# A change to a kernel

A Trainium2 kernel in Tile. Each change is traced through the code before it is run; then its result is given, and at the end why.

## The inputs

From the reference program:

~~~python
kernel_name = 'mk_gnn_resnorm_d1_gnn_r8_62d724'
~~~

The reference program's inputs, by name, type and shape:

~~~text
x: float32 [8192, 256]
src: int32 [131072]
dst: int32 [131072]
edge_attr_64: float32 [131072, 64]
L0_gnn_w_e: float32 [64, 256]
L0_gnn_b_e: float32 [256]
L0_gnn_w1: float32 [256, 256]
L0_gnn_b1: float32 [256]
L0_gnn_w2: float32 [256, 256]
L0_gnn_b2: float32 [256]
L0_gnn_bn1_g: float32 [256]
L0_gnn_bn1_b: float32 [256]
L0_gnn_in_w: float32 [768, 256]
L0_gnn_in_b: float32 [768]
L0_gnn_out_w: float32 [256, 256]
L0_gnn_out_b: float32 [256]
L0_gnn_bn2_g: float32 [256]
L0_gnn_bn2_b: float32 [256]
L0_gnn_m_w1: float32 [256, 512]
L0_gnn_m_b1: float32 [512]
L0_gnn_m_w2: float32 [512, 256]
L0_gnn_m_b2: float32 [256]
L0_gnn_bn3_g: float32 [256]
L0_gnn_bn3_b: float32 [256]
~~~

## The kernel

This version passes the check below.

~~~python
from contextlib import ExitStack
import concourse.bass as bass
import concourse.tile as tile
from concourse import mybir
from concourse.bass import ds
from concourse.masks import make_identity
from concourse._compat import with_exitstack
FP = mybir.dt.float32
I32 = mybir.dt.int32
AF = mybir.ActivationFunctionType
ALU = mybir.AluOpType
AX = mybir.AxisListType
PSUM = bass.MemoryType.PSUM
DRAM = bass.MemoryType.DRAM
PE = mybir.EngineType.PE
P = 128
N, C, E, ED, H, NPG = 8192, 256, 131072, 64, 4, 32
DH = C // H
KC = C // P
BE = 1024
NB = E // BE
NH = 4
WN = P // NH
TJ = BE // NH // P
TB = NH * TJ
NPB = N // NB
WB = 3 * NPB
CH = 512
NCH = N // CH
BPC = NB // NCH
TN = CH // P
GT = P // NPG
NX = 8
ND = 2
AGG_ROWS = N + 2 * P
TE = 8
RS = 1.0 / (1.0 + 1e-5) ** 0.5
LN_EPS = 1e-5
VECS = ["b1", "b2", "bn1_g", "bn1_b", "in_b", "out_b", "bn2_g", "bn2_b", "m_b1", "m_b2", "bn3_g", "bn3_b"]
@with_exitstack
def gnn_kernel(ctx: ExitStack, tc: tile.TileContext, x, src, dst, edge_attr, w, out):
    nc = tc.nc
    const = ctx.enter_context(tc.tile_pool(name="const", bufs=1))
    dram = ctx.enter_context(tc.tile_pool(name="dram", bufs=1, space=DRAM))
    srcd = const.tile([P, ND * NH, TJ], I32, name="srcd")
    nc.sync.dma_start(srcd, src[0 : ND * BE].rearrange("(g p j) -> p g j", p=P, j=TJ))
    ident = const.tile([P, P], FP, name="ident")
    make_identity(nc, ident)
    iota_n = const.tile([P, WB], FP, name="iota_n")
    nc.gpsimd.iota(iota_n, pattern=[[1, WB]], base=0, channel_multiplier=0, allow_small_or_imprecise_dtypes=True)
    iota_p = const.tile([P, 1], FP, name="iota_p")
    nc.gpsimd.iota(iota_p, pattern=[[0, 1]], base=0, channel_multiplier=1, allow_small_or_imprecise_dtypes=True)
    eps_t = const.tile([P, 1], FP, name="eps_t")
    nc.vector.memset(eps_t, LN_EPS)
    xb = dram.tile([N, C], FP, name="xb")
    agg = dram.tile([AGG_ROWS, C], FP, name="agg")
    srci = const.tile([P, NB, TB], I32, name="srci")
    rel = const.tile([P, NB, TB], FP, name="rel")
    wrow = const.tile([P, NB], FP, name="wrow")
    width = const.tile([1, 1], I32, name="width")
    we = const.tile([P, C], FP, name="we")
    be = const.tile([P, C], FP, name="be")
    w1 = const.tile([P, KC, C], FP, name="w1")
    w2 = const.tile([P, KC, C], FP, name="w2")
    mw1 = const.tile([P, KC, 2 * C], FP, name="mw1")
    mw2 = const.tile([P, 2 * KC, C], FP, name="mw2")
    inT = const.tile([P, KC, 3 * C], FP, name="inT")
    outT = const.tile([P, KC, C], FP, name="outT")
    nrows = sum(w[v].shape[0] // P for v in VECS)
    vec = const.tile([P, nrows], FP, name="vec")
    col = {}
    r = 0
    for v in VECS:
        n = w[v].shape[0] // P
        col[v] = (r, n)
        r += n
    def v_(name, i=0, n=1):
        return vec[:, col[name][0] + i : col[name][0] + i + n]
    bd = const.tile([P, TN, H, GT, NPG], FP, name="bd")
    s1 = const.tile([P, KC], FP, name="s1")
    s2 = const.tile([P, KC], FP, name="s2")
    s3 = const.tile([P, KC], FP, name="s3")
    s12 = const.tile([P, KC], FP, name="s12")
    cA = const.tile([P, KC], FP, name="cA")
    c3 = const.tile([P, KC], FP, name="c3")
    fast = ExitStack()
    epool = fast.enter_context(tc.tile_pool(name="edge", bufs=1))
    npool = fast.enter_context(tc.tile_pool(name="node", bufs=1))
    xs_of = {}
    def gather(b):
        xs = epool.tile([P, NH, TJ, C], FP, name="xs", tag="xs", bufs=5)
        for h in range(NH):
            for j in range(TJ):
                idx = srcd[:, b * NH + h, j : j + 1] if b < ND else srci[:, b, h * TJ + j : h * TJ + j + 1]
                nc.gpsimd.indirect_dma_start(
                    out=xs[:, h, j, :],
                    out_offset=None,
                    in_=x if b < NX else xb[:, :],
                    in_offset=bass.IndirectOffsetOnAxis(ap=idx, axis=0),
                )
        xs_of[b] = xs
    ea_of = {}
    def load_edges(b):
        ea = epool.tile([P, NH, TJ * ED], FP, name="ea", tag="ea", bufs=4)
        nc.sync.dma_start(
            ea, edge_attr[b * BE : (b + 1) * BE, :].rearrange("(h p j) d -> p h (j d)", h=NH, j=TJ)
        )
        ea_of[b] = ea
    gather(0)
    load_edges(0)
    gather(1)
    with tc.tile_pool(name="setup", bufs=1) as sp, tc.tile_pool(name="setup_ps", bufs=4, space=PSUM) as sps:
        srci_r = sp.tile([P, BE], I32, name="srci_r", tag="list", bufs=3)
        dsti_r = sp.tile([P, BE], I32, name="dsti_r", tag="list", bufs=3)
        nc.sync.dma_start(srci_r, src.rearrange("(s e) -> s e", s=NB))
        nc.sync.dma_start(dsti_r, dst.rearrange("(s e) -> s e", s=NB))
        nc.scalar.dma_start(be, w["b_e"][None, :].to_broadcast([P, C]))
        for h in range(2):
            nc.scalar.dma_start(we[h * ED : (h + 1) * ED, :], w["w_e"])
        in_r = sp.tile([P, 3 * KC, C], FP, name="in_r")
        out_r = sp.tile([P, KC, C], FP, name="out_r")
        nc.scalar.dma_start(in_r, w["in_w"].rearrange("(o p) c -> p o c", p=P))
        vec_r = sp.tile([nrows, P], FP, name="vec_r")
        for v in VECS:
            r, n = col[v]
            nc.scalar.dma_start(vec_r[r : r + n, :], w[v].rearrange("(r p) -> r p", p=P))
        nc.scalar.dma_start(out_r, w["out_w"].rearrange("(o p) c -> p o c", p=P))
        nc.scalar.dma_start(w1, w["w1"].rearrange("(k p) m -> p k m", p=P))
        nc.scalar.dma_start(w2, w["w2"].rearrange("(k p) m -> p k m", p=P))
        nc.scalar.dma_start(mw1, w["m_w1"].rearrange("(k p) m -> p k m", p=P))
        nc.scalar.dma_start(mw2, w["m_w2"].rearrange("(k p) m -> p k m", p=P))
        load_edges(1)
        srcf = sp.tile([P, NH, P, TJ], FP, name="srcf", tag="list", bufs=3)
        nc.vector.tensor_copy(srcf.rearrange("s h p j -> s (h p j)"), srci_r)
        dstf = sp.tile([P, NH, P, TJ], FP, name="dstf", tag="list", bufs=3)
        nc.vector.tensor_copy(dstf.rearrange("s h p j -> s (h p j)"), dsti_r)
        for h in range(NH):
            ps = sps.tile([P, TJ, NB], FP, name="ps", tag="ps")
            for j in range(TJ):
                nc.tensor.transpose(ps[:, j, :], srcf[:, h, :, j], ident)
            nc.vector.tensor_copy(srci[:, :, h * TJ : (h + 1) * TJ].rearrange("p s j -> p j s"), ps)
        dst3 = dstf.rearrange("s h p j -> s h (p j)")
        lo = sp.tile([P, NH], FP, name="lo")
        hi = sp.tile([P, NH], FP, name="hi")
        nc.vector.tensor_reduce(lo, dst3, AX.X, ALU.min)
        nc.vector.tensor_reduce(hi, dst3, AX.X, ALU.max)
        nc.vector.tensor_sub(dst3, dst3, lo[:, :, None].to_broadcast([P, NH, BE // NH]))
        for h in range(NH):
            ps = sps.tile([P, TJ, NB], FP, name="ps", tag="ps")
            for j in range(TJ):
                nc.tensor.transpose(ps[:, j, :], dstf[:, h, :, j], ident)
            nc.vector.tensor_copy(rel[:, :, h * TJ : (h + 1) * TJ].rearrange("p s j -> p j s"), ps)
        base = sp.tile([P, 1], FP, name="base")
        nc.vector.tensor_scalar(base, iota_p, float(NPB), float(-NPB), ALU.mult, ALU.add)
        over = sp.tile([P, 3, NH], FP, name="over")
        nc.vector.tensor_sub(over[:, 0, :], hi, lo)
        nc.vector.tensor_scalar(over[:, 0, :], over[:, 0, :], float(WN - 1), None, ALU.subtract)
        nc.vector.tensor_scalar(lo, lo, base, None, ALU.subtract)
        nc.vector.tensor_scalar(over[:, 1, :], lo, -1.0, None, ALU.mult)
        nc.vector.tensor_scalar(over[:, 2, :], hi, base, float(WB - 1), ALU.subtract, ALU.subtract)
        worst = sp.tile([P, 1], FP, name="worst")
        nc.vector.tensor_reduce(worst, over.rearrange("p a h -> p (a h)"), AX.X, ALU.max)
        lo2 = sp.tile([P, NH, WN], FP, name="lo2")
        nc.vector.tensor_copy(lo2, lo[:, :, None].to_broadcast([P, NH, WN]))
        iota_w = sp.tile([P, 1], FP, name="iota_w")
        nc.vector.tensor_copy(iota_w, iota_p)
        for h in range(1, NH):
            step = sp.tile([P, 1], FP, name="step", tag="step", bufs=2)
            nc.vector.tensor_scalar(step, iota_p, float(h * WN), float(-WN), ALU.is_ge, ALU.mult)
            nc.vector.tensor_add(iota_w, iota_w, step)
        ps = sps.tile([P, 2, NB], FP, name="ps", tag="ps")
        nc.tensor.transpose(ps[:, 0, :], lo2.rearrange("p h n -> p (h n)"), ident)
        nc.tensor.transpose(ps[:, 1, :], worst.to_broadcast([P, P]), ident)
        nc.vector.tensor_scalar(wrow, ps[:, 0, :], iota_w, None, ALU.add)
        widthf = sp.tile([1, 1], FP, name="widthf")
        nc.vector.tensor_reduce(widthf, ps[0:1, 1, :], AX.X, ALU.max)
        nc.vector.tensor_scalar(widthf, widthf, 0.0, None, ALU.max)
        nc.vector.tensor_copy(width, widthf)
        nc.vector.memset(bd, 0.0)
        for rows, cols, no in ((in_r, inT, 3 * KC), (out_r, outT, KC)):
            for o in range(no):
                ps = sps.tile([P, KC, P], FP, name="ps", tag="ps")
                for k in range(KC):
                    nc.tensor.transpose(ps[:, k, :], rows[:, o, k * P : (k + 1) * P], ident)
                nc.scalar.copy(cols[:, :, o * P : (o + 1) * P], ps)
        ps = sps.tile([P, nrows], FP, name="ps", tag="ps")
        nc.tensor.transpose(ps, vec_r, ident[:nrows, :nrows])
        nc.vector.tensor_copy(vec, ps)
        for s, g in ((s1, "bn1_g"), (s2, "bn2_g"), (s3, "bn3_g")):
            nc.vector.tensor_scalar(s, v_(g, 0, KC), RS, None, ALU.mult)
        nc.vector.tensor_add(s12, s1, s2)
        t1 = sp.tile([P, KC], FP, name="t1")
        t2 = sp.tile([P, KC], FP, name="t2")
        nc.vector.tensor_mul(t1, s1, v_("b2", 0, KC))
        nc.vector.tensor_mul(t2, s2, v_("out_b", 0, KC))
        nc.vector.tensor_add(t1, t1, v_("bn1_b", 0, KC))
        nc.vector.tensor_add(t2, t2, v_("bn2_b", 0, KC))
        nc.vector.tensor_add(cA, t1, t2)
        t3 = sp.tile([P, KC], FP, name="t3")
        nc.vector.tensor_mul(t3, s3, v_("m_b2", 0, KC))
        nc.vector.tensor_add(c3, t3, v_("bn3_b", 0, KC))
        for c in range(NCH):
            tag = ("h1", "y", "zT", "y")[c % 4]
            xp = npool.tile([P, TN, C], FP, name="xp", tag=tag, bufs=2 if tag == "y" else 1)
            rows = slice(c * CH, (c + 1) * CH)
            nc.sync.dma_start(xp, x[rows, :].rearrange("(p t) c -> p t c", p=P))
            nc.vector.tensor_add(xp, xp, be[:, None, :].to_broadcast([P, TN, C]))
            nc.sync.dma_start(xb[rows, :].rearrange("(p t) c -> p t c", p=P), xp)
    def attention(n0, st, pool, bank):
        xn = st["xn"] = pool.tile([P, TN, C], FP, name="xn", tag="xn", bufs=3)
        nc.sync.dma_start(xn, x[ds(n0, CH), :].rearrange("(t p) c -> p t c", p=P))
        xT = st["xT"] = pool.tile([P, KC, CH], FP, name="xT", tag="xT", bufs=3)
        hA = st["hA"] = pool.tile([P, KC, CH], FP, name="hA", tag="hA", bufs=3)
        for k in range(KC):
            ps = bank()
            for t in range(TN):
                nc.tensor.transpose(ps[:, t * P : (t + 1) * P], xn[:, t, k * P : (k + 1) * P], ident)
            nc.scalar.copy(xT[:, k, :], ps)
            nc.scalar.activation(
                hA[:, k, :], xT[:, k, :], AF.Identity, scale=s12[:, k : k + 1], bias=cA[:, k : k + 1]
            )
        yield 0.9
        qk = pool.tile([P, 2 * KC, CH], FP, name="qk", tag="qk")
        for o in range(2 * KC):
            ps = bank()
            for k in range(KC):
                nc.tensor.matmul(
                    ps, inT[:, k, o * P : (o + 1) * P], xT[:, k, :], start=(k == 0), stop=(k == KC - 1)
                )
            nc.scalar.activation(qk[:, o, :], ps, AF.Identity, bias=v_("in_b", o))
            yield 1.7
        vn = pool.tile([P, TN, C], FP, name="vn", tag="vn")
        for t0 in range(0, TN, 2):
            ps = bank()
            for t in range(t0, t0 + 2):
                for k in range(KC):
                    nc.tensor.matmul(
                        ps[:, (t - t0) * C : (t - t0 + 1) * C],
                        xT[:, k, t * P : (t + 1) * P],
                        inT[:, k, 2 * C :],
                        start=(k == 0),
                        stop=(k == KC - 1),
                    )
            nc.vector.tensor_copy(vn[:, t0 : t0 + 2, :].rearrange("p t c -> p (t c)"), ps)
            yield 1.7
        pr = pool.tile([P, TN, H, NPG], FP, name="pr", tag="pr")
        for hh in range(H // 2):
            two = [bank(), bank()]
            for t in range(TN):
                for s in range(2):
                    a = t * P
                    nc.tensor.matmul(
                        two[s][:, a : a + P],
                        qk[s * DH : (s + 1) * DH, hh, a : a + P],
                        qk[s * DH : (s + 1) * DH, KC + hh, a : a + P],
                        start=True,
                        stop=True,
                    )
            for s in range(2):
                ps4 = two[s].rearrange("p (t k) -> p t k", t=TN)
                for g in range(GT):
                    q = slice(g * NPG, (g + 1) * NPG)
                    nc.scalar.copy(pr[q, :, 2 * hh + s, :], ps4[q, :, q])
            yield 0.9
        prf = pr.rearrange("p t h k -> p (t h k)")
        pr3 = pr.rearrange("p t h k -> p (t h) k")
        mx = pool.tile([P, TN * H], FP, name="mx", tag="mx")
        nc.vector.tensor_reduce(mx, pr3, AX.X, ALU.max)
        nc.vector.tensor_sub(pr3, pr3, mx[:, :, None].to_broadcast([P, TN * H, NPG]))
        nc.scalar.activation(prf, prf, AF.Exp, scale=1.0 / DH**0.5)
        sm = pool.tile([P, TN * H], FP, name="sm", tag="sm")
        nc.vector.tensor_reduce(sm, pr3, AX.X, ALU.add)
        nc.vector.reciprocal(sm, sm)
        nc.vector.tensor_mul(pr3, pr3, sm[:, :, None].to_broadcast([P, TN * H, NPG]))
        for g in range(GT):
            q = slice(g * NPG, (g + 1) * NPG)
            nc.vector.transpose(bd[q, :, :, g, :].rearrange("p t h q -> p (t h) q"), pr3[q])
        yield 0.0
        oT = pool.tile([P, KC, CH], FP, name="oT", tag="oT")
        for k in range(KC):
            ps = bank()
            for t in range(TN):
                for s in range(2):
                    h = 2 * k + s
                    nc.tensor.matmul(
                        ps[s * DH : (s + 1) * DH, t * P : (t + 1) * P],
                        vn[:, t, h * DH : (h + 1) * DH],
                        bd[:, t, h].rearrange("p g q -> p (g q)"),
                        start=True,
                        stop=True,
                    )
            nc.scalar.activation(oT[:, k, :], ps, AF.Identity, bias=v_("in_b", 2 * KC + k))
            yield 0.9
        for o in range(KC):
            ps = bank()
            for k in range(KC):
                nc.tensor.matmul(
                    ps, outT[:, k, o * P : (o + 1) * P], oT[:, k, :], start=(k == 0), stop=(k == KC - 1)
                )
            nc.vector.scalar_tensor_tensor(
                hA[:, o, :], ps, s2[:, o : o + 1], hA[:, o, :], op0=ALU.mult, op1=ALU.add
            )
            yield 1.7
    def dense(n0, st, pool, bank):
        xn, tT, hA = st["xn"], st["xT"], st["hA"]
        def layer(wt, nk, o, act):
            ps = bank()
            for k in range(nk):
                nc.tensor.matmul(
                    ps, wt[:, k, o * P : (o + 1) * P], act[:, k, :], start=(k == 0), stop=(k == nk - 1)
                )
            return ps
        h1 = pool.tile([P, KC, CH], FP, name="h1", tag="h1")
        for o in range(KC):
            nc.scalar.activation(h1[:, o, :], layer(w1, KC, o, tT), AF.Relu, bias=v_("b1", o))
            yield 1.7
        for o in range(KC):
            nc.vector.scalar_tensor_tensor(
                hA[:, o, :], layer(w2, KC, o, h1), s1[:, o : o + 1], hA[:, o, :], op0=ALU.mult, op1=ALU.add
            )
            yield 1.7
        m1 = pool.tile([P, 2 * KC, CH], FP, name="m1", tag="m1")
        for o in range(2 * KC):
            nc.scalar.activation(m1[:, o, :], layer(mw1, KC, o, hA), AF.Relu, bias=v_("m_b1", o))
            yield 1.7
        zT = pool.tile([P, KC, CH], FP, name="zT", tag="zT")
        for o in range(KC):
            nc.scalar.activation(
                zT[:, o, :], hA[:, o, :], AF.Identity, scale=s3[:, o : o + 1], bias=c3[:, o : o + 1]
            )
        for o in range(KC):
            nc.vector.scalar_tensor_tensor(
                zT[:, o, :], layer(mw2, 2 * KC, o, m1), s3[:, o : o + 1], zT[:, o, :], op0=ALU.mult, op1=ALU.add
            )
            yield 3.4
        y = pool.tile([P, TN, C], FP, name="y", tag="y", bufs=2)
        st6 = pool.tile([P, TN, 6], FP, name="st", tag="st")
        mv = pool.tile([P, TN, 2], FP, name="mv", tag="mv")
        for t2 in range(0, TN, 2):
            ps = bank()
            for t in range(2):
                for k in range(KC):
                    nc.tensor.transpose(
                        ps[:, t * C + k * P : t * C + (k + 1) * P],
                        zT[:, k, (t2 + t) * P : (t2 + t + 1) * P],
                        ident,
                    )
            nc.vector.tensor_add(y[:, t2 : t2 + 2, :], ps.rearrange("p (t c) -> p t c", t=2), xn[:, t2 : t2 + 2, :])
        for t in range(TN):
            nc.vector.bn_stats(st6[:, t, :], y[:, t, :])
            nc.vector.bn_aggr(mv[:, t, :], st6[:, t, :])
        rstd = pool.tile([P, TN], FP, name="rstd", tag="rstd")
        nc.scalar.activation(rstd, mv[:, :, 1], AF.Sqrt, bias=eps_t)
        nc.vector.reciprocal(rstd, rstd)
        for t in range(TN):
            nc.vector.tensor_scalar(
                y[:, t, :], y[:, t, :], mv[:, t, 0:1], rstd[:, t : t + 1], ALU.subtract, ALU.mult
            )
        nc.sync.dma_start(out[ds(n0, CH), :].rearrange("(t p) c -> p t c", p=P), y)
        yield 0.9
    pps = fast.enter_context(tc.tile_pool(name="fast_ps", bufs=1, space=PSUM))
    chunk = [{} for _ in range(NCH)]
    def bank():
        return pps.tile([P, CH], FP, name="at", tag="at", bufs=2)
    eaT_of, ws_of, l2_of = {}, {}, {}
    def edge_transpose(b):
        ea = ea_of.pop(b)
        tp = pps.tile([P, TB // 2, P], FP, name="tp", tag="sm", bufs=1)
        for u in range(TB // 2):
            h, jj = divmod(u, TJ // 2)
            nc.tensor.transpose(tp[:, u, :], ea[:, h, jj * P : (jj + 1) * P], ident)
        eaT = epool.tile([P, TB // 2, P], FP, name="eaT", tag="eaT", bufs=2)
        nc.scalar.copy(eaT, tp)
        eaT_of[b] = eaT
    def edge_products(b):
        eaT, xs = eaT_of.pop(b), xs_of[b]
        for h in range(0, NH, 2):
            pe = [pps.tile([P, 2, C], FP, name=f"pe{i}", tag=f"pe{i}", bufs=2) for i in range(2)]
            for u in range(2):
                for i in range(2):
                    rows = slice(i * ED, (i + 1) * ED)
                    nc.tensor.matmul(pe[i][:, u, :], eaT[rows, h + u, :], we[rows, :], start=True, stop=True)
            for i in range(2):
                half = xs[:, h : h + 2, i, :]
                nc.vector.tensor_add(half, pe[i], half)
                if b < NX:
                    nc.vector.tensor_add(half, half, be[:, None, :].to_broadcast([P, 2, C]))
            nc.scalar.activation(xs[:, h : h + 2], xs[:, h : h + 2], AF.Relu)
    def edge_sums(b):
        xs = xs_of.pop(b)
        oh = epool.tile([P, TB, WN], FP, name="oh", tag="oh", bufs=2)
        nc.vector.tensor_tensor(
            oh,
            iota_n[:, None, :WN].to_broadcast([P, TB, WN]),
            rel[:, b, :, None].to_broadcast([P, TB, WN]),
            ALU.is_equal,
        )
        pw = pps.tile([P, C], FP, name="pw", tag="sm", bufs=1)
        for j in range(TJ):
            for h in range(NH):
                nc.tensor.matmul(
                    pw[h * WN : (h + 1) * WN, :], oh[:, h * TJ + j, :], xs[:, h, j, :],
                    start=(j == 0), stop=(j == TJ - 1),
                )
        ws = epool.tile([P, C], FP, name="ws", tag="ws", bufs=2)
        nc.scalar.copy(ws, pw)
        ws_of[b] = ws
    def edge_place(b):
        i, odd = divmod(b, 2)
        ws = ws_of.pop(b)
        oh2 = epool.tile([P, WB], FP, name="oh2", tag="oh2", bufs=2)
        nc.vector.tensor_scalar(oh2, iota_n, wrow[:, b : b + 1], None, ALU.is_equal)
        if not odd:
            l2_of[i] = pps.tile([P, KC, 4 * NPB], FP, name="l2", tag="l2", bufs=1)
        l2 = l2_of[i]
        for k in range(KC):
            nc.tensor.matmul(
                l2[:, k, odd * NPB : odd * NPB + WB], ws[:, k * P : (k + 1) * P], oh2,
                start=(not odd and k == 0), stop=bool(odd), skip_group_check=True,
            )
        if odd:
            n = 2 * i * NPB - NPB
            for c in range(max(n, 0) // CH, (min(n + 4 * NPB, N) - 1) // CH + 1):
                a, z = max(n, c * CH), min(n + 4 * NPB, (c + 1) * CH)
                xT = chunk[c]["xT"][:, :, a - c * CH : z - c * CH]
                nc.vector.tensor_add(xT, l2[:, :, a - n : z - n], xT)
    class Work:
        def __init__(self):
            self.gens, self.owed = [], 0.0
        def add(self, *gens):
            self.gens += gens
        def run(self, us):
            self.owed += us
            while self.gens and self.owed > 0:
                g = self.gens.pop(0)
                t = next(g, None)
                if t is not None:
                    self.owed -= t
                    self.gens.append(g)
            if not self.gens:
                self.owed = min(self.owed, 0.0)
    work = Work()
    PER = 39.0 / BPC
    with tc.manual_schedule(engines={PE}):
        for c in range(2):
            for _ in attention(c * CH, chunk[c], npool, bank):
                pass
        edge_transpose(0)
        for b in range(NB + 1):
            if b + 2 < NB:
                load_edges(b + 2)
                gather(b + 2)
            if b % BPC == 3:
                c = b // BPC
                if c + 1 < NCH and c >= 1:
                    work.add(attention((c + 1) * CH, chunk[c + 1], npool, bank))
                if c >= 1:
                    work.add(dense((c - 1) * CH, chunk[c - 1], npool, bank))
            if b + 1 < NB:
                edge_transpose(b + 1)
            if b < NB:
                edge_products(b)
            work.run(PER / 2)
            if b >= 1:
                edge_sums(b - 1)
            work.run(PER / 2)
            if b >= 1:
                edge_place(b - 1)
        work.run(1e9)
        for _ in dense((NCH - 1) * CH, chunk[NCH - 1], npool, bank):
            pass
    fast.close()
    wide = nc.values_load(width[0:1, 0:1])
    with tc.If(wide > 0):
        with tc.tile_pool(name="gen", bufs=1) as pool, tc.tile_pool(name="gen_ps", bufs=1, space=PSUM) as ps_pool:
            iota_g = pool.tile([P, P], FP, name="iota_g")
            nc.vector.tensor_copy(iota_g, iota_n[:, :P])
            before = pool.tile([P, P], FP, name="before")
            nc.vector.tensor_scalar(before, iota_g, iota_p, None, ALU.is_lt)
            spare = pool.tile([P, 1], FP, name="spare")
            nc.vector.tensor_scalar(spare, iota_p, float(AGG_ROWS - P), None, ALU.add)
            zeros = pool.tile([P, C], FP, name="zeros")
            nc.vector.memset(zeros, 0.0)
            nc.sync.dma_start(
                agg.rearrange("(p r) c -> p r c", p=P), zeros[:, None, :].to_broadcast([P, AGG_ROWS // P, C])
            )
            with tc.For_i(0, E, P * TE) as e0:
                ea = pool.tile([P, TE, ED], FP, name="gea")
                nc.sync.dma_start(ea, edge_attr[ds(e0, P * TE), :].rearrange("(p j) d -> p j d", j=TE))
                si = pool.tile([P, TE], I32, name="gsi")
                nc.sync.dma_start(si, src[ds(e0, P * TE)].rearrange("(p j) -> p j", j=TE))
                di = pool.tile([P, TE], I32, name="gdi")
                nc.sync.dma_start(di, dst[ds(e0, P * TE)].rearrange("(p j) -> p j", j=TE))
                df = pool.tile([P, TE], FP, name="gdf")
                nc.vector.tensor_copy(df, di)
                xs = pool.tile([P, TE, C], FP, name="gxs")
                for j in range(TE):
                    nc.gpsimd.indirect_dma_start(
                        out=xs[:, j, :],
                        out_offset=None,
                        in_=xb[:, :],
                        in_offset=bass.IndirectOffsetOnAxis(ap=si[:, j : j + 1], axis=0),
                    )
                for j in range(TE):
                    tp = ps_pool.tile([ED, P], FP, name="gtp", bufs=1)
                    nc.tensor.transpose(tp, ea[:, j, :], ident)
                    et = pool.tile([ED, P], FP, name="get", bufs=2)
                    nc.scalar.copy(et, tp)
                    pe = ps_pool.tile([P, C], FP, name="gpe", bufs=2)
                    nc.tensor.matmul(pe, et, we[:ED, :], start=True, stop=True)
                    msg = pool.tile([P, C], FP, name="gmsg", bufs=2)
                    nc.vector.tensor_add(msg, pe, xs[:, j, :])
                    nc.scalar.activation(msg, msg, AF.Relu)
                    d = df[:, j : j + 1]
                    pt = ps_pool.tile([P, P], FP, name="gpt", bufs=1)
                    nc.tensor.transpose(pt, d.to_broadcast([P, P]), ident)
                    same = pool.tile([P, P], FP, name="gsame", bufs=2)
                    nc.vector.tensor_scalar(same, pt, d, None, ALU.is_equal)
                    pw = ps_pool.tile([P, C], FP, name="gpw", bufs=2)
                    nc.tensor.matmul(pw, same, msg, start=True, stop=True)
                    ws = pool.tile([P, C], FP, name="gws", bufs=2)
                    nc.vector.tensor_copy(ws, pw)
                    dup = pool.tile([P, 4], FP, name="gdup", bufs=2)
                    scr = pool.tile([P, P], FP, name="gscr", bufs=2)
                    nc.vector.scalar_tensor_tensor(
                        scr, same, 1.0, before, op0=ALU.mult, op1=ALU.mult, accum_out=dup[:, 0:1]
                    )
                    nc.vector.tensor_scalar(dup[:, 1:2], dup[:, 0:1], 0.0, None, ALU.is_gt)
                    nc.vector.tensor_sub(dup[:, 2:3], spare, d)
                    nc.vector.tensor_mul(dup[:, 3:4], dup[:, 1:2], dup[:, 2:3])
                    wi = pool.tile([P, 1], I32, name="gwi", bufs=2)
                    nc.vector.tensor_add(wi, dup[:, 3:4], d)
                    nc.gpsimd.indirect_dma_start(
                        out=agg[:, :],
                        out_offset=bass.IndirectOffsetOnAxis(ap=wi[:, :1], axis=0),
                        in_=ws,
                        in_offset=None,
                        compute_op=ALU.add,
                    )
        with tc.tile_pool(name="gfin", bufs=1) as pool, tc.tile_pool(name="gfin_ps", bufs=1, space=PSUM) as ps_pool:
            def gbank():
                return ps_pool.tile([P, CH], FP, name="gat", tag="gat", bufs=4)
            with tc.For_i(0, N, CH) as n0:
                st = {}
                for _ in attention(n0, st, pool, gbank):
                    pass
                tn = pool.tile([P, TN, C], FP, name="tn")
                nc.sync.dma_start(tn, agg[ds(n0, CH), :].rearrange("(t p) c -> p t c", p=P))
                for k in range(KC):
                    ps = gbank()
                    for t in range(TN):
                        nc.tensor.transpose(ps[:, t * P : (t + 1) * P], tn[:, t, k * P : (k + 1) * P], ident)
                    nc.vector.tensor_add(st["xT"][:, k, :], ps, st["xT"][:, k, :])
                for _ in dense(n0, st, pool, gbank):
                    pass
_WEIGHTS = ["w_e", "b_e", "w1", "b1", "w2", "b2", "bn1_g", "bn1_b", "in_w", "in_b", "out_w", "out_b",
            "bn2_g", "bn2_b", "m_w1", "m_b1", "m_w2", "m_b2", "bn3_g", "bn3_b"]
_INS = ["x", "src", "dst", "edge_attr_64"] + [f"L0_gnn_{n}" for n in _WEIGHTS]
def kernel(**inputs):
    import numpy as _np
    import concourse.bacc as _bacc
    from concourse.bass_utils import run_bass_kernel_spmd as _run
    nc = _bacc.Bacc("TRN2", target_bir_lowering=False, num_devices=1)
    arrays, args = {}, {}
    for name in _INS:
        a = _np.ascontiguousarray(inputs[name])
        arrays[f"in_{name}_dram"] = a
        args[name] = nc.dram_tensor(
            f"in_{name}_dram", a.shape, mybir.dt.from_np(a.dtype), kind="ExternalInput"
        ).ap()
    out = nc.dram_tensor("out_0_dram", (N, C), FP, kind="ExternalOutput").ap()
    with tile.TileContext(nc) as tc:
        gnn_kernel(
            tc, args["x"], args["src"], args["dst"], args["edge_attr_64"],
            {n: args[f"L0_gnn_{n}"] for n in _WEIGHTS}, out,
        )
    r = _run(nc, [arrays], core_ids=[0])
    return r.results[0]["out_0_dram"]
~~~

## The check

Each version is built for the chip and then run in the instruction-level simulator with its race detector on. The run must end, and the outputs must be finite and agree with the reference within bounds. A version can fail by a data race, a semaphore race, a deadlock, NaN or inf, wrong values, a read of memory that it has not written, or a refusal by the build. The simulator fills memory that was never written with NaN and refuses most reads of bytes that still belong to an earlier tile. Tile gives a tile its slot at its first write; tiles of one tag take their slots in the order in which the code first writes them, while other ready work may be reordered; a deadlock over slots is found when the kernel is built. The race detector takes semaphore waits and drains, with what follows from them, as order. Queue order serves between TensorE's matmuls and transposes, except in the row-tile case below; on another engine it does not order a compute instruction's write after an earlier compute instruction's read, whatever the distance. It also counts as data races, when nothing orders them, two engines on one PSUM bank and 32-partition quadrant, reads included; two matmuls from different row tiles of one tiling mode into one bank and quadrant; and two Pool instructions in which different Q7 cores both read or both write the same 16 partitions, the cores being counted from each operand's start partition. A wait on an engine's compute instruction covers its earlier compute instructions. Most reads of SBUF or PSUM bytes last written under another tensor's name are refused, padding included.

## Change 1, to the kernel above

~~~diff
--- before.py
+++ after.py
@@ -24,13 +24,14 @@
 TJ = BE // NH // P
 TB = NH * TJ
 NPB = N // NB
-WB = 3 * NPB
+WB = 160
+WL = 48
 CH = 512
 NCH = N // CH
 BPC = NB // NCH
 TN = CH // P
 GT = P // NPG
-NX = 8
+NX = 13
 ND = 2
 AGG_ROWS = N + 2 * P
 TE = 8
@@ -88,7 +89,7 @@
     npool = fast.enter_context(tc.tile_pool(name="node", bufs=1))
     xs_of = {}
     def gather(b):
-        xs = epool.tile([P, NH, TJ, C], FP, name="xs", tag="xs", bufs=5)
+        xs = epool.tile([P, NH, TJ, C], FP, name="xs", tag="xs", bufs=6)
         for h in range(NH):
             for j in range(TJ):
                 idx = srcd[:, b * NH + h, j : j + 1] if b < ND else srci[:, b, h * TJ + j : h * TJ + j + 1]
@@ -110,15 +111,15 @@
     load_edges(0)
     gather(1)
     with tc.tile_pool(name="setup", bufs=1) as sp, tc.tile_pool(name="setup_ps", bufs=4, space=PSUM) as sps:
-        srci_r = sp.tile([P, BE], I32, name="srci_r", tag="list", bufs=3)
-        dsti_r = sp.tile([P, BE], I32, name="dsti_r", tag="list", bufs=3)
+        srci_r = npool.tile([P, BE], I32, name="srci_r", tag="y", bufs=2)
+        dsti_r = npool.tile([P, BE], I32, name="dsti_r", tag="y", bufs=2)
         nc.sync.dma_start(srci_r, src.rearrange("(s e) -> s e", s=NB))
         nc.sync.dma_start(dsti_r, dst.rearrange("(s e) -> s e", s=NB))
         nc.scalar.dma_start(be, w["b_e"][None, :].to_broadcast([P, C]))
         for h in range(2):
             nc.scalar.dma_start(we[h * ED : (h + 1) * ED, :], w["w_e"])
-        in_r = sp.tile([P, 3 * KC, C], FP, name="in_r")
-        out_r = sp.tile([P, KC, C], FP, name="out_r")
+        in_r = npool.tile([P, 3 * KC, C], FP, name="in_r", tag="m1")
+        out_r = npool.tile([P, KC, C], FP, name="out_r", tag="h1")
         nc.scalar.dma_start(in_r, w["in_w"].rearrange("(o p) c -> p o c", p=P))
         vec_r = sp.tile([nrows, P], FP, name="vec_r")
         for v in VECS:
@@ -130,9 +131,9 @@
         nc.scalar.dma_start(mw1, w["m_w1"].rearrange("(k p) m -> p k m", p=P))
         nc.scalar.dma_start(mw2, w["m_w2"].rearrange("(k p) m -> p k m", p=P))
         load_edges(1)
-        srcf = sp.tile([P, NH, P, TJ], FP, name="srcf", tag="list", bufs=3)
+        srcf = npool.tile([P, NH, P, TJ], FP, name="srcf", tag="zT")
         nc.vector.tensor_copy(srcf.rearrange("s h p j -> s (h p j)"), srci_r)
-        dstf = sp.tile([P, NH, P, TJ], FP, name="dstf", tag="list", bufs=3)
+        dstf = npool.tile([P, NH, P, TJ], FP, name="dstf", tag="y", bufs=2)
         nc.vector.tensor_copy(dstf.rearrange("s h p j -> s (h p j)"), dsti_r)
         for h in range(NH):
             ps = sps.tile([P, TJ, NB], FP, name="ps", tag="ps")
@@ -151,7 +152,7 @@
                 nc.tensor.transpose(ps[:, j, :], dstf[:, h, :, j], ident)
             nc.vector.tensor_copy(rel[:, :, h * TJ : (h + 1) * TJ].rearrange("p s j -> p j s"), ps)
         base = sp.tile([P, 1], FP, name="base")
-        nc.vector.tensor_scalar(base, iota_p, float(NPB), float(-NPB), ALU.mult, ALU.add)
+        nc.vector.tensor_scalar(base, iota_p, float(NPB), float(-WL), ALU.mult, ALU.add)
         over = sp.tile([P, 3, NH], FP, name="over")
         nc.vector.tensor_sub(over[:, 0, :], hi, lo)
         nc.vector.tensor_scalar(over[:, 0, :], over[:, 0, :], float(WN - 1), None, ALU.subtract)
@@ -199,18 +200,11 @@
         t3 = sp.tile([P, KC], FP, name="t3")
         nc.vector.tensor_mul(t3, s3, v_("m_b2", 0, KC))
         nc.vector.tensor_add(c3, t3, v_("bn3_b", 0, KC))
-        for c in range(NCH):
-            tag = ("h1", "y", "zT", "y")[c % 4]
-            xp = npool.tile([P, TN, C], FP, name="xp", tag=tag, bufs=2 if tag == "y" else 1)
-            rows = slice(c * CH, (c + 1) * CH)
-            nc.sync.dma_start(xp, x[rows, :].rearrange("(p t) c -> p t c", p=P))
-            nc.vector.tensor_add(xp, xp, be[:, None, :].to_broadcast([P, TN, C]))
-            nc.sync.dma_start(xb[rows, :].rearrange("(p t) c -> p t c", p=P), xp)
     def attention(n0, st, pool, bank):
-        xn = st["xn"] = pool.tile([P, TN, C], FP, name="xn", tag="xn", bufs=3)
+        xn = st["xn"] = pool.tile([P, TN, C], FP, name="xn", tag="xn", bufs=4)
         nc.sync.dma_start(xn, x[ds(n0, CH), :].rearrange("(t p) c -> p t c", p=P))
-        xT = st["xT"] = pool.tile([P, KC, CH], FP, name="xT", tag="xT", bufs=3)
-        hA = st["hA"] = pool.tile([P, KC, CH], FP, name="hA", tag="hA", bufs=3)
+        xT = st["xT"] = pool.tile([P, KC, CH], FP, name="xT", tag="xT", bufs=4)
+        hA = st["hA"] = pool.tile([P, KC, CH], FP, name="hA", tag="hA", bufs=4)
         for k in range(KC):
             ps = bank()
             for t in range(TN):
@@ -301,29 +295,31 @@
                 hA[:, o, :], ps, s2[:, o : o + 1], hA[:, o, :], op0=ALU.mult, op1=ALU.add
             )
             yield 1.7
-    def dense(n0, st, pool, bank):
-        xn, tT, hA = st["xn"], st["xT"], st["hA"]
+    def dense(n0, st, pool, bank, t_a=0, t_z=TN):
+        nt = t_z - t_a
+        cs, ts, part = slice(t_a * P, t_z * P), slice(t_a, t_z), nt / TN
+        xn, tT, hA = st["xn"][:, ts, :], st["xT"][:, :, cs], st["hA"][:, :, cs]
         def layer(wt, nk, o, act):
-            ps = bank()
+            ps = bank()[:, : nt * P]
             for k in range(nk):
                 nc.tensor.matmul(
                     ps, wt[:, k, o * P : (o + 1) * P], act[:, k, :], start=(k == 0), stop=(k == nk - 1)
                 )
             return ps
-        h1 = pool.tile([P, KC, CH], FP, name="h1", tag="h1")
+        h1 = pool.tile([P, KC, CH], FP, name="h1", tag="h1")[:, :, : nt * P]
         for o in range(KC):
             nc.scalar.activation(h1[:, o, :], layer(w1, KC, o, tT), AF.Relu, bias=v_("b1", o))
-            yield 1.7
+            yield 1.7 * part
         for o in range(KC):
             nc.vector.scalar_tensor_tensor(
                 hA[:, o, :], layer(w2, KC, o, h1), s1[:, o : o + 1], hA[:, o, :], op0=ALU.mult, op1=ALU.add
             )
-            yield 1.7
-        m1 = pool.tile([P, 2 * KC, CH], FP, name="m1", tag="m1")
+            yield 1.7 * part
+        m1 = pool.tile([P, 2 * KC, CH], FP, name="m1", tag="m1")[:, :, : nt * P]
         for o in range(2 * KC):
             nc.scalar.activation(m1[:, o, :], layer(mw1, KC, o, hA), AF.Relu, bias=v_("m_b1", o))
-            yield 1.7
-        zT = pool.tile([P, KC, CH], FP, name="zT", tag="zT")
+            yield 1.7 * part
+        zT = pool.tile([P, KC, CH], FP, name="zT", tag="zT")[:, :, : nt * P]
         for o in range(KC):
             nc.scalar.activation(
                 zT[:, o, :], hA[:, o, :], AF.Identity, scale=s3[:, o : o + 1], bias=c3[:, o : o + 1]
@@ -332,32 +328,31 @@
             nc.vector.scalar_tensor_tensor(
                 zT[:, o, :], layer(mw2, 2 * KC, o, m1), s3[:, o : o + 1], zT[:, o, :], op0=ALU.mult, op1=ALU.add
             )
-            yield 3.4
-        y = pool.tile([P, TN, C], FP, name="y", tag="y", bufs=2)
+            yield 3.4 * part
+        y = pool.tile([P, TN, C], FP, name="y", tag="y", bufs=2)[:, :nt, :]
         st6 = pool.tile([P, TN, 6], FP, name="st", tag="st")
         mv = pool.tile([P, TN, 2], FP, name="mv", tag="mv")
-        for t2 in range(0, TN, 2):
-            ps = bank()
-            for t in range(2):
+        for t2 in range(0, nt, 2):
+            n2 = min(2, nt - t2)
+            ps = bank()[:, : n2 * C].rearrange("p (t c) -> p t c", t=n2)
+            for t in range(n2):
                 for k in range(KC):
                     nc.tensor.transpose(
-                        ps[:, t * C + k * P : t * C + (k + 1) * P],
-                        zT[:, k, (t2 + t) * P : (t2 + t + 1) * P],
-                        ident,
-                    )
-            nc.vector.tensor_add(y[:, t2 : t2 + 2, :], ps.rearrange("p (t c) -> p t c", t=2), xn[:, t2 : t2 + 2, :])
-        for t in range(TN):
+                        ps[:, t, k * P : (k + 1) * P], zT[:, k, (t2 + t) * P : (t2 + t + 1) * P], ident
+                    )
+            nc.vector.tensor_add(y[:, t2 : t2 + n2, :], ps, xn[:, t2 : t2 + n2, :])
+        for t in range(nt):
             nc.vector.bn_stats(st6[:, t, :], y[:, t, :])
             nc.vector.bn_aggr(mv[:, t, :], st6[:, t, :])
         rstd = pool.tile([P, TN], FP, name="rstd", tag="rstd")
-        nc.scalar.activation(rstd, mv[:, :, 1], AF.Sqrt, bias=eps_t)
-        nc.vector.reciprocal(rstd, rstd)
-        for t in range(TN):
+        nc.scalar.activation(rstd[:, :nt], mv[:, :nt, 1], AF.Sqrt, bias=eps_t)
+        nc.vector.reciprocal(rstd[:, :nt], rstd[:, :nt])
+        for t in range(nt):
             nc.vector.tensor_scalar(
                 y[:, t, :], y[:, t, :], mv[:, t, 0:1], rstd[:, t : t + 1], ALU.subtract, ALU.mult
             )
-        nc.sync.dma_start(out[ds(n0, CH), :].rearrange("(t p) c -> p t c", p=P), y)
-        yield 0.9
+        nc.sync.dma_start(out[ds(n0 + t_a * P, nt * P), :].rearrange("(t p) c -> p t c", p=P), y)
+        yield 0.9 * part
     pps = fast.enter_context(tc.tile_pool(name="fast_ps", bufs=1, space=PSUM))
     chunk = [{} for _ in range(NCH)]
     def bank():
@@ -406,24 +401,36 @@
         nc.scalar.copy(ws, pw)
         ws_of[b] = ws
     def edge_place(b):
-        i, odd = divmod(b, 2)
+        alone = b >= NB - 2
+        odd = 0 if alone else b % 2
         ws = ws_of.pop(b)
         oh2 = epool.tile([P, WB], FP, name="oh2", tag="oh2", bufs=2)
         nc.vector.tensor_scalar(oh2, iota_n, wrow[:, b : b + 1], None, ALU.is_equal)
         if not odd:
-            l2_of[i] = pps.tile([P, KC, 4 * NPB], FP, name="l2", tag="l2", bufs=1)
-        l2 = l2_of[i]
+            l2_of[0] = pps.tile([P, KC, NPB + WB], FP, name="l2", tag="l2", bufs=1)
+        l2 = l2_of[0]
         for k in range(KC):
             nc.tensor.matmul(
                 l2[:, k, odd * NPB : odd * NPB + WB], ws[:, k * P : (k + 1) * P], oh2,
-                start=(not odd and k == 0), stop=bool(odd), skip_group_check=True,
-            )
-        if odd:
-            n = 2 * i * NPB - NPB
-            for c in range(max(n, 0) // CH, (min(n + 4 * NPB, N) - 1) // CH + 1):
-                a, z = max(n, c * CH), min(n + 4 * NPB, (c + 1) * CH)
+                start=(not odd and k == 0), stop=bool(odd or alone), skip_group_check=True,
+            )
+        if odd or alone:
+            n = (b - odd) * NPB - WL
+            end = n + odd * NPB + WB
+            for c in range(max(n, 0) // CH, (min(end, N) - 1) // CH + 1):
+                a, z = max(n, c * CH), min(end, (c + 1) * CH)
                 xT = chunk[c]["xT"][:, :, a - c * CH : z - c * CH]
                 nc.vector.tensor_add(xT, l2[:, :, a - n : z - n], xT)
+    xp_of = {}
+    def copy_x(i):
+        for c in range(2 * i - 2, 2 * i):
+            if c >= 0:
+                nc.sync.dma_start(xb[c * CH : (c + 1) * CH, :].rearrange("(p t) c -> p t c", p=P), xp_of.pop(c))
+        for c in range(2 * i, min(2 * i + 2, NCH)):
+            tag = ("h1", "y", "zT", "y")[c % 4]
+            xp = xp_of[c] = npool.tile([P, TN, C], FP, name="xp", tag=tag, bufs=2 if tag == "y" else 1)
+            nc.sync.dma_start(xp, x[c * CH : (c + 1) * CH, :].rearrange("(p t) c -> p t c", p=P))
+            nc.vector.tensor_add(xp, xp, be[:, None, :].to_broadcast([P, TN, C]))
     class Work:
         def __init__(self):
             self.gens, self.owed = [], 0.0
@@ -442,20 +449,23 @@
     work = Work()
     PER = 39.0 / BPC
     with tc.manual_schedule(engines={PE}):
-        for c in range(2):
-            for _ in attention(c * CH, chunk[c], npool, bank):
-                pass
+        first = [attention(c * CH, chunk[c], npool, bank) for c in range(2)]
+        for g in first:
+            next(g)
+        work.add(*first)
         edge_transpose(0)
         for b in range(NB + 1):
             if b + 2 < NB:
                 load_edges(b + 2)
+            if b <= NCH // 2:
+                copy_x(b)
+            if b + 2 < NB:
                 gather(b + 2)
-            if b % BPC == 3:
-                c = b // BPC
-                if c + 1 < NCH and c >= 1:
-                    work.add(attention((c + 1) * CH, chunk[c + 1], npool, bank))
-                if c >= 1:
-                    work.add(dense((c - 1) * CH, chunk[c - 1], npool, bank))
+            c, at = divmod(b, BPC)
+            if at == 0 and 1 <= c < NCH - 1:
+                work.add(attention((c + 1) * CH, chunk[c + 1], npool, bank))
+            if at == 3 and 1 <= c < NCH:
+                work.add(dense((c - 1) * CH, chunk[c - 1], npool, bank))
             if b + 1 < NB:
                 edge_transpose(b + 1)
             if b < NB:
@@ -463,12 +473,16 @@
             work.run(PER / 2)
             if b >= 1:
                 edge_sums(b - 1)
-            work.run(PER / 2)
+            if b < NB:
+                work.run(PER / 2)
             if b >= 1:
                 edge_place(b - 1)
+            if b == NB - 2:
+                work.add(dense((NCH - 1) * CH, chunk[NCH - 1], npool, bank, 0, 2))
+            if b == NB - 1:
+                work.add(dense((NCH - 1) * CH, chunk[NCH - 1], npool, bank, 2, 3))
+        work.add(dense((NCH - 1) * CH, chunk[NCH - 1], npool, bank, 3, 4))
         work.run(1e9)
-        for _ in dense((NCH - 1) * CH, chunk[NCH - 1], npool, bank):
-            pass
     fast.close()
     wide = nc.values_load(width[0:1, 0:1])
     with tc.If(wide > 0):
~~~

### Trace

1. The diff, in order.
 - Constants: `WB` 192 to 160, new `WL = 48`, `NX` 8 to 13.
 - `gather`: tag `xs` 5 to 6 slots.
 - Setup: `srci_r`, `dsti_r`, `dstf` move to tag `y`, `in_r` to `m1`, `out_r` to `h1`, `srcf` to `zT`, all in `npool`. `base` uses `-WL`. The loop that filled `xb` goes.
 - `attention`: `xn`, `xT`, `hA` go to 4 slots.
 - `dense`: takes a tile range `t_a..t_z`.
 - `edge_place`: `l2` is `[P, KC, 224]`, with `alone` blocks 126 and 127.
 - `copy_x`: refills `xb` over iterations 0 to 8 using tags `h1`, `y`, `zT`.
 - Main schedule: the first two attentions become generators in `work`, later attentions are added at `at == 0`, and the last dense is split in three.

2. Constants first. `iota_n` is 160 wide; its readers take `:WN`, `:P` (128) and the whole row, all in range. `base = 64*p - 48` and `over[:, 2, :]` uses `WB - 1 = 159`, so the guard matches the window [64b-48, 64b+112). A block outside it sets `width`, and the general path runs. Consistent.

3. Space in bytes per partition.
 - const: 512+640+4096+4096+512+1024+1024+2048+2048+4096+4096+6144+2048+8192, plus about 480 of small tiles: about 41,056.
 - edge: xs 49152, ea 8192, eaT 4096, oh 2048, ws 2048, oh2 1280: 66,816.
 - node: xn, xT, hA 49152, qk 8192, vn 4096, pr 2048, oT 4096, h1 4096, m1 8192, zT 4096, y 8192, small about 290: about 92,450.
 - setup: about 1,500.
 The total is about 201,800, against the roughly 208 KiB (212,992) that the Trainium skill's SBUF page gives as usable. It fits. PSUM: at 2, sm 1, pe0 2, pe1 2, l2 1 make 8 banks, and `l2` takes 2*224*4 = 1792 bytes, inside one bank.

4. Setup tags. `y` has two slots: `srci_r`, `dsti_r`, then `dstf`, which waits for `srci_r`. The last reader of `srci_r` is the copy into `srcf`, emitted earlier and independent of `dstf`. `in_r` needs 6144 bytes of the 8192 in `m1`. No cycle here.

5. `edge_place`. For an even b, k=0 has `start=True` and clears the bank's written-bits; k=1 then overwrites. The odd partner adds on columns 64..159 and overwrites 160..223. All 224 columns read are written. Blocks 126 and 127 each start a fresh tile and read 160 columns or fewer. Range for pair (0,1): n=-48, end=176, so a=0, z=176. For b=127: n=8080, end clipped to 8192. Sound.

6. Does the in-place add to `xT` come ahead of attention's own reads of x? Each `work.run(PER / 2)` grants 2.4375. Before `edge_place(1)` in iteration 2 there are six runs, 14.625 in all, so 9 steps of 1.7 are taken in rotation: five of chunk 0 (qk o=0..3, vn t=0,1) and four of chunk 1. The add touches columns 0..175; the remaining vn step reads columns 256..511. By the end of iteration 3, eight runs (19.5) give 12 steps, so that vn step is emitted ahead of `edge_place(3)` (columns 80..303). The emission order gives right values.

7. `copy_x`. Chunks 14 and 15 are stored to `xb` in iteration 8. The first gather from `xb` is block 13, emitted at iteration 11. Blocks below 13 add `be` in `edge_products`. `xb` is complete ahead of its reads.

8. The interleaving of the first two attentions. `work.add(*first)` puts g0 and g1 in one list, and `run` does `g = self.gens.pop(0)` ... `self.gens.append(g)`, so they alternate. Which tags do both use? `qk = pool.tile([P, 2 * KC, CH], FP, name="qk", tag="qk")` in `npool`, which has `bufs=1`. Before the change chunk 0's attention ran to its end before chunk 1's began; later attentions shared the list only with `dense`, whose tags include `h1`, `m1`, `zT`, `y`.

9. Trace with slots. Iteration 0, first run, owed 2.4375:
 - g0 step 1: matmul to bank A, activation writes chunk 0's `qk`, which takes the only slot.
 - owed 0.7375, so g1 step 1: matmul to bank B, then `nc.scalar.activation(qk[:, o, :], ps, ...)` is the first write of chunk 1's `qk`. It needs the slot.
 The slot is released after all accessors of chunk 0's `qk`. The last are the score matmuls `qk[s * DH : (s + 1) * DH, hh, a : a + P]` in g0's steps 7 and 8, emitted several iterations later.

10. Can the rest still reach g0's step 7? Under `manual_schedule(engines={PE})` TensorE keeps the written order: g0 s1, g1 s1, g0 s2, g1 s2, g0 s3, with edge work between.
 - Bank B stays held by g1 s1, whose only reader is the blocked activation.
 - g0 s2 uses bank A once g0 s1 is evacuated, and is evacuated in turn.
 - g1 s2 takes bank A; its activation also writes chunk 1's `qk` and is blocked.
 - g0 s3 asks for `tag="at", bufs=2`: both banks are held.
 So g0 s3 waits for a bank, the banks wait for chunk 1's `qk`, that waits for the release of chunk 0's `qk`, and that waits for g0 s7, which lies behind g0 s3 in TensorE order and needs its result besides. A closed cycle.

11. Could another ready instruction break it? The blocked activations have no other destination, `at` has no third slot, and tiles of one tag are first written in code order. Moving scalar or vector work earlier frees neither. `vn`, `pr` and `oT` are single-slot as well and would raise the same question later.

12. Remaining places, briefly.
 - Last dense pieces: after `edge_place(125)` columns 7680..7935 are final, since block 126 starts at 8016; after 126, columns up to 8063 are final, since block 127 starts at 8080. Values are right.
 - dense(14) added at b=123 may overlap the dense pieces added at 126 and 127 in the rotation, all using single-slot `h1`, `m1`, `zT`; a second possible cycle, met later.
 - `rstd[:, :nt]` and `mv[:, :nt, 1]` read only what was written.

13. Weighing. Window, bank flags, ranges, space and `xb` order all close. The fault met first is the slot cycle of `qk` and the `at` banks between the two first attentions. It follows from emission order alone and depends on no input. Forecast: the build's scheduler finds no way forward and reports a deadlock.

Verdict before the run: it deadlocks (chance of passing: 4 in 100).

### Result

The version deadlocked.

~~~text
DeadlockException: Deadlock detected!
Tile oh_705 (needed by I-706, InstTensorTensor from kernel.py::387) is waiting for a slot of tag 'oh' (without tag= or offset=, a tile's tag is its name) of pool 'edge' (bufs=2); all of that tag's slots are held by oh_509, oh_603.
Tile oh2_724 (needed by I-725, InstTensorScalarPtr from kernel.py::408) is waiting for a slot of tag 'oh2' (without tag= or offset=, a tile's tag is its name) of pool 'edge' (bufs=2); all of that tag's slots are held by oh2_526, oh2_623.
Tile xs_739 (needed by I-742, InstDMACopy from kernel.py::96) is waiting for a slot of tag 'xs' (without tag= or offset=, a tile's tag is its name) of pool 'edge' (bufs=6); all of that tag's slots are held by xs_101, xs_128, xs_369, xs_447, xs_541, xs_638.
Tile qk_428 (needed by I-432, InstActivation from kernel.py::224) is waiting for a slot of tag 'qk' (without tag= or offset=, a tile's tag is its name) of pool 'node' (bufs=1); all of that tag's slots are held by qk_423.
Tile at_505 (needed by I-506, InstMatmult from kernel.py::221) is waiting for a slot of tag 'at' (without tag= or offset=, a tile's tag is its name) of pool 'fast_ps' (bufs=2); all of that tag's slots are held by at_429, at_501.
Tile ea_920 (needed by I-921, InstDMACopy from kernel.py::106) is waiting for a slot of tag 'ea' (without tag= or offset=, a tile's tag is its name) of pool 'edge' (bufs=4); all of that tag's slots are held by ea_437, ea_531, ea_628, ea_729.
Tile xn_2823 (needed by I-2824, InstDMACopy from kernel.py::205) is waiting for a slot of tag 'xn' (without tag= or offset=, a tile's tag is its name) of pool 'node' (bufs=4); all of that tag's slots are held by xn_1271, xn_2055, xn_318, xn_336.
If the tiles on a line above must be live at the same time, raise bufs= for their tag or give some of them another tag.
  line 586, in kernel: with tile.TileContext(nc) as tc:
~~~

## Trying a fix

Steps 8 to 10 found it: `qk_428` waits for the slot of `qk_423`, and `at_505` for `at_429` and `at_501`. One chained generator keeps the first attentions apart. Step 12's rotation slip also closes a cycle among the last dense pieces, so they are chained too.

~~~diff
--- before.py
+++ after.py
@@ -453,5 +453,5 @@
         for g in first:
             next(g)
-        work.add(*first)
+        work.add(t for g in first for t in g)
         edge_transpose(0)
         for b in range(NB + 1):
@@ -479,8 +479,9 @@
                 edge_place(b - 1)
             if b == NB - 2:
-                work.add(dense((NCH - 1) * CH, chunk[NCH - 1], npool, bank, 0, 2))
+                last = [dense((NCH - 1) * CH, chunk[NCH - 1], npool, bank, 0, 2)]
+                work.add(t for g in last for t in g)
             if b == NB - 1:
-                work.add(dense((NCH - 1) * CH, chunk[NCH - 1], npool, bank, 2, 3))
-        work.add(dense((NCH - 1) * CH, chunk[NCH - 1], npool, bank, 3, 4))
+                last.append(dense((NCH - 1) * CH, chunk[NCH - 1], npool, bank, 2, 3))
+        last.append(dense((NCH - 1) * CH, chunk[NCH - 1], npool, bank, 3, 4))
         work.run(1e9)
     fast.close()
~~~

Chunk 0 finishes with `qk` before chunk 1 writes it. Six runs grant 14.625, past the 10.2 of chunk 0's `xT` reads; both attentions need 34.4 and end before iteration 8. At iteration 127 dense(14) owes only its last step, emitted first. The first last piece costs 10.65, so its list is extended before it runs out. Space is unchanged; the remaining risk is a hidden fault. Chance of passing: 85 in 100.

The patched version passed the check.

The pass confirms that the `qk` cycle is gone; the patched version was not run on a chip. The patch cures the fault and gives up only the alternation of the two first attentions and of the last dense pieces. No run tested the tail hunks alone, so that cycle stays unproven. The order of dense(14) against those pieces still rests on the counts, so chaining it as well would be firmer.

## Why change 1 failed

The deciding rule is Tile's slot release: a tile's slot is free only after all its accessors, and `manual_schedule(engines={PE})` in the code fixes TensorE's order, so the holder's last readers cannot overtake a matmul that waits for a bank. Before change 1 a plain loop ran chunk 0's attention to its end before chunk 1's began, so single-slot `qk` was always released in time.

On a chip. The build stops while the instructions are being ordered, so no program exists and nothing reaches a chip.

The trace in hindsight. The forecast was right, by the right cause. Steps 8 to 10 decided it: two generators alternating on single-slot `qk`, then both `at` banks held by chunk 1.

Step 8's clause that later attentions shared the list only with `dense` is not quite true of the version before the change: one attention and one dense cost 39.4 against the 39.0 granted per eight iterations, so later in the run the tail of one attention can share the list with the start of the next. The forecast does not rest on it. The recounted sums hold: 66,816 and about 92,450 bytes, 14.625 over six runs, 1792 bytes for `l2`.

The failing run settles steps 9 and 10: `qk_428` waits for `qk_423`, and `at_505` for the two held banks. Step 12's second possible cycle was never reached there. By the same grants dense(14) owes only its last step when the first last piece starts, so the likelier clash is among the three pieces themselves. The patched version puts them in one chain.

To carry over. When a change interleaves generators that used to run one after another, list the tags both write and compare with `bufs`. With an engine's order fixed, check that the holder's last reader is emitted before the next holder's blocked writes tie up slots that the way to that reader needs, here the two `at` banks.
